# A change to a kernel

A Trainium2 kernel in raw Bass. Each change is traced through the code before it is run; then its result is given, and at the end why.

## The inputs

The reference program's inputs, by name, type and shape:

~~~text
r_x_dense: float32 [512, 13]
r_x_sparse: int32 [512, 26]
L0_rec_emb_tables: float32 [26, 12500, 32]
L0_rec_lin_tables: float32 [26, 12500]
L0_rec_W0: float32 [845, 1024]
L0_rec_b0: float32 [1024]
L0_rec_W1: float32 [1024, 512]
L0_rec_b1: float32 [512]
L0_rec_W2: float32 [512, 256]
L0_rec_b2: float32 [256]
L0_rec_Wout: float32 [256, 1]
L0_rec_bout: float32 [1]
~~~

## The kernel

This version passes the check below.

~~~python
from contextlib import ExitStack
import concourse.bass as bass
from concourse import mybir
ALU = mybir.AluOpType
ACT = mybir.ActivationFunctionType
AX = mybir.AxisListType
F32 = mybir.dt.float32
I32 = mybir.dt.int32
U8 = mybir.dt.uint8
P = 128
BLOCK = 32
BANK = 512
QUADS = 6
SLICES = QUADS + 1
TAIL_SLICE = QUADS
BLOCKS = 16
RING = 4
LAST_CHUNKS = ((0, 3), (3, 4))
FILLED = range(3, 15)
WHOLE = range(5)
QUARTERS = P // BLOCK
BY_ROW = ((4, 7), (4, 11), (4, 15))
LOADED = 32
BATCHES = len(BY_ROW) * P // LOADED
SP_ROWS = [(unit * P + a, n) for unit in range(3) for a, n in ((0, 32), (32, 32), (64, 32))]
ACT_ROWS = {2 * n + 1: [(n // 2 * P + 96 + n % 2 * 16, 16)] for n in range(6)}
def slice_order(b):
    early = [q for q in range(QUADS) if (q, b) in BY_ROW]
    return [TAIL_SLICE] + early + [q for q in range(QUADS) if q not in early]
def slices_before(b):
    return 1 + sum((q, b) in BY_ROW for q in range(QUADS))
def gather_order():
    order = [(TAIL_SLICE, 0)]
    for b in range(BLOCKS):
        if b % 2 == 1 and b != BLOCKS - 1:
            order.append((TAIL_SLICE, b // 2 + 1))
        order += [(q, b) for q in range(QUADS) if (q, b) not in BY_ROW]
    return order
def deepfm(nc, table, cyclic, first_slots, slots, single_slots, w0, w1, w2, dense_t, columns, spreads, out):
    rows, ROW = table.shape
    D = ROW - 1
    BATCH = out.shape[0]
    EXTRA = dense_t.shape[0]
    IN, H1 = w0.shape
    H2, H3 = w2.shape
    PAIR = P // 2
    TAIL = PAIR + EXTRA
    FEATURES = (IN - EXTRA) // D
    VOCAB = rows // FEATURES
    PAIRS = BLOCKS // 2
    FIRST = first_slots.shape[2]
    GATHERS = FIRST + slots.shape[2]
    ROW_BYTES = 4 * ROW
    M1, M2, M3 = H1 // P, H2 // P, H3 // P
    assert BATCH == BLOCKS * BLOCK and D == BLOCK and QUADS * P + TAIL == IN and H3 == 2 * P
    BOUT, SEL = 0, 1
    COLUMNS = columns.shape[1]
    with ExitStack() as ctx:
        def sb(name, shape, dt=F32):
            return ctx.enter_context(nc.sbuf_tensor(name, shape, dt))
        def ps(name, shape):
            return ctx.enter_context(nc.psum_tensor(name, shape, F32))
        def sem(name):
            return ctx.enter_context(nc.semaphore(name))
        slot = [sb("first_slot", [P, 2, FIRST], I32), sb("slot", [P, 2, GATHERS - FIRST], I32)]
        low = sb("low", [P, GATHERS])
        row_id = sb("row_id", [P, GATHERS], I32)
        single_slot = sb("single_slot", [BATCHES, 3, LOADED], I32)
        single_wrap = sb("single_wrap", [BATCHES, LOADED])
        single_wrapped = sb("single_wrapped", [BATCHES, LOADED])
        single_low = sb("single_low", [BATCHES, LOADED])
        first_byte = sb("first_byte", [BATCHES, LOADED], I32)
        quad_rows = sb("quad_rows", [P, QUADS, BLOCKS, ROW])
        pair_rows = sb("pair_rows", [P, PAIRS, ROW])
        x_t = sb("x_t", [P, SLICES, BATCH])
        w0_sb = sb("w0_sb", [P, SLICES, H1])
        w1_sb = sb("w1_sb", [P, M1, H2])
        w2_sb = sb("w2_sb", [P, M2, H3])
        col = sb("col", [P, COLUMNS])
        weight = sb("weight", [P, 1])
        warm = sb("warm", [1, 1])
        quad_squares = sb("quad_squares", [P, BLOCKS, QUADS, D])
        pair_squares = sb("pair_squares", [P, PAIRS, D])
        quad_sq = sb("quad_sq", [P, BLOCKS])
        pair_sq = sb("pair_sq", [P, PAIRS])
        quad_lin = sb("quad_lin", [P, BLOCKS])
        part = sb("part", [P, BLOCKS])
        pair_part = sb("pair_part", [P, PAIRS])
        emb_sum = sb("emb_sum", [P, BATCH])
        spread = sb("spread", [P, (H3 + H2 + H3) // QUARTERS])
        zero_row = sb("zero_row", [1, P])
        zero_id = sb("zero_id", [P, 1], I32)
        unread = sb("unread", [P, ROW])
        r1 = sb("r1", [P, BLOCKS, H1 // QUARTERS])
        r2 = sb("r2", [P, BLOCKS, H2 // QUARTERS])
        h1_t = sb("h1_t", [P, BLOCKS, M1, BLOCK])
        h2_t = sb("h2_t", [P, BLOCKS, M2, BLOCK])
        r3 = sb("r3", [P, BLOCKS, H3 // QUARTERS])
        dnn = sb("dnn", [P, BLOCKS])
        s_sq = sb("s_sq", [P, BATCH])
        probs = sb("probs", [1, BATCH])
        ps1 = ps("ps1", [P, M1 // 2, 2, BANK // 2])
        ps2 = ps("ps2", [P, M2 // 2, 2, BANK // 2])
        ps3 = ps("ps3", [P, M3, BANK // 2])
        ps_row = ps("ps_row", [P, BANK])
        slot_loaded = [sem(f"slot_loaded{n}") for n in range(2)]
        single_slot_loaded = sem("single_slot_loaded")
        single_step = sem("single_step")
        first_bytes_ready = sem("first_bytes_ready")
        row_landed = [sem(f"row_landed{n}") for n in range(len(BY_ROW))]
        col_loaded = sem("col_loaded")
        dense_loaded = sem("dense_loaded")
        w0_loaded = [sem(f"w0_loaded{k}") for k in range(SLICES)]
        w1_loaded = [sem(f"w1_loaded{k}") for k in range(2)]
        w2_loaded = sem("w2_loaded")
        warm_set = sem("warm_set")
        id_step = sem("id_step")
        ids_ready = sem("ids_ready")
        stored = sem("stored")
        weight_set = sem("weight_set")
        zeroed = sem("zeroed")
        zero_row_set = sem("zero_row_set")
        zero_id_set = sem("zero_id_set")
        unread_gathered = sem("unread_gathered")
        spread_loaded = sem("spread_loaded")
        opened = sem("opened")
        l1_biased = sem("l1_biased")
        l2_biased = sem("l2_biased")
        pair_gathered = [sem(f"pair_gathered{n}") for n in range(BLOCKS // 2)]
        gathered = [[sem(f"gathered{b}_{q}") for q in range(QUADS)] for b in range(RING)]
        x_ready = [sem(f"x_ready{b}") for b in range(BLOCKS)]
        l0_done = sem("l0_done")
        r1_ready = sem("r1_ready")
        h1_t_ready = sem("h1_t_ready")
        l1_done = sem("l1_done")
        r2_ready = sem("r2_ready")
        h2_t_ready = sem("h2_t_ready")
        l2_done = sem("l2_done")
        dnn_ready = sem("dnn_ready")
        emb_step = sem("emb_step")
        emb_ready = sem("emb_ready")
        squares_ready = sem("squares_ready")
        lin_ready = sem("lin_ready")
        pair_part_ready = sem("pair_part_ready")
        part_ready = sem("part_ready")
        part_full = sem("part_full")
        s_done = sem("s_done")
        s_sq_ready = sem("s_sq_ready")
        logit_done = sem("logit_done")
        probs_ready = sem("probs_ready")
        l0_whole = [ps1[:, 2 * n, :, :].rearrange("p a b -> p (a b)")[:, 0:H1 // QUARTERS] for n in range(2)]
        l0_split = [[ps1[:, 2 * n + half, 0, 0:P] for half in range(2)] for n in range(2)]
        def l0_halves(n):
            if n in WHOLE:
                return [l0_whole[n % 2][:, half * P:(half + 1) * P] for half in range(2)]
            return l0_split[n % 2]
        l1_out = ps2[:, 0, 0, 0:H2 // QUARTERS]
        l2_out = ps2[:, 1, 0, 0:H3 // QUARTERS]
        out_weight = spread[:, 0:H3 // QUARTERS]
        l1_bias = spread[:, H3 // QUARTERS:(H3 + H2) // QUARTERS]
        l2_bias = spread[:, (H3 + H2) // QUARTERS:]
        s_out = ps3[0:BLOCK, 0, 0:D]
        row_out = ps_row[0:1, 0:BLOCK]
        cols = [slice(b * BLOCK, (b + 1) * BLOCK) for b in range(BLOCKS)]
        block = ctx.enter_context(nc.Block())
        table_bytes = table.rearrange("a b -> (a b)").bitcast(U8)
        def fetch_rows(queue, engine, first, count):
            batch, at = divmod(first, LOADED)
            queue.wait_ge(first_bytes_ready, 1)
            _, bytes_ = nc.values_load_multi_w_load_instructions(
                first_byte[batch:batch + 1, at:at + count], engines=[engine], min_val=0,
                max_val=(rows - 1) * ROW_BYTES,
                skip_runtime_bounds_check_because="VectorE has clamped these rows into the table")
            for single, byte in enumerate(bytes_, first):
                unit, p = divmod(single, P)
                q, b = BY_ROW[unit]
                queue.dma_start(quad_rows[p:p + 1, q, b, :].bitcast(U8),
                                table_bytes[bass.ds(byte, ROW_BYTES)].rearrange("(a b) -> a b", a=1)
                                ).then_inc(row_landed[unit], 16)
        @block.sync
        def _(sp):
            sp.dma_start(slot[0][:], first_slots).then_inc(slot_loaded[0], 16)
            sp.dma_start(single_slot[:], single_slots).then_inc(single_slot_loaded, 16)
            sp.dma_start(slot[1][:], slots).then_inc(slot_loaded[1], 16)
            for first, count in SP_ROWS:
                fetch_rows(sp, mybir.EngineType.SP, first, count)
            whole = out.rearrange("(a b) -> a b", a=1)
            last = (BLOCKS - 1) * BLOCK
            sp.wait_ge(probs_ready, BLOCKS - 1)
            sp.dma_start(whole[:, 0:last], probs[:, 0:last]).then_inc(stored, 16)
            sp.wait_ge(probs_ready, BLOCKS)
            sp.dma_start(whole[:, last:], probs[:, last:]).then_inc(stored, 16)
            sp.wait_ge(stored, 32)
        @block.gpsimd
        def _(pool):
            def gather(done, dst, at):
                pool.indirect_dma_start(
                    out=dst, out_offset=None, in_=cyclic,
                    in_offset=bass.IndirectOffsetOnAxis(ap=row_id[:, at:at + 1], axis=0),
                ).then_inc(done, 16)
            pool.wait_ge(zero_id_set, 1)
            pool.indirect_dma_start(out=unread[:], out_offset=None, in_=cyclic,
                                    in_offset=bass.IndirectOffsetOnAxis(ap=zero_id[:], axis=0)
                                    ).then_inc(unread_gathered, 16)
            pool.wait_ge(ids_ready, 1)
            for at, (k, b) in enumerate(gather_order()):
                if at == FIRST:
                    pool.wait_ge(ids_ready, 2)
                if k == TAIL_SLICE:
                    gather(pair_gathered[b], pair_rows[:, b, :], at)
                else:
                    if k == 0 and b >= RING:
                        pool.wait_ge(x_ready[b - RING], SLICES)
                    gather(gathered[b % RING][k], quad_rows[:, k, b, :], at)
            pool.wait_ge(unread_gathered, 16)
        @block.vector
        def _(dve):
            nc.vector.memset(zero_id[:], 0).then_inc(zero_id_set, 1)
            nc.vector.memset(warm[:], 0.0).then_inc(warm_set, 1)
            nc.vector.memset(weight[:], 0.5).then_inc(weight_set, 1)
            nc.vector.memset(zero_row[:], 0.0).then_inc(zero_row_set, 1)
            def row_ids(piece, some):
                raw, second = slot[piece][:, 0, :], slot[piece][:, 1, :]
                dve.wait_ge(slot_loaded[piece], 16)
                nc.vector.scalar_tensor_tensor(low[:, some], raw, float(VOCAB - 1), second, ALU.min, ALU.add
                                               ).then_inc(id_step, 1)
                dve.wait_ge(id_step, piece + 1)
                nc.vector.scalar_tensor_tensor(row_id[:, some], second, -float(VOCAB), low[:, some], ALU.add, ALU.max
                                               ).then_inc(ids_ready, 1)
            row_ids(0, slice(0, FIRST))
            raw, row0, byte0 = (single_slot[:, n, :] for n in range(3))
            dve.wait_ge(single_slot_loaded, 16)
            nc.vector.tensor_scalar(single_wrap[:], raw, 0.0, float(VOCAB), ALU.is_lt, ALU.mult).then_inc(single_step, 1)
            nc.vector.scalar_tensor_tensor(single_low[:], raw, float(VOCAB - 1), row0, ALU.min, ALU.add
                                           ).then_inc(single_step, 1)
            dve.wait_ge(single_step, 2)
            nc.vector.tensor_tensor(single_wrapped[:], single_wrap[:], single_low[:], ALU.add).then_inc(single_step, 1)
            dve.wait_ge(single_step, 3)
            nc.vector.scalar_tensor_tensor(first_byte[:], single_wrapped[:], float(ROW_BYTES), byte0, ALU.mult, ALU.max
                                           ).then_inc(first_bytes_ready, 1)
            row_ids(1, slice(FIRST, GATHERS))
            nc.vector.memset(s_sq[:], 0.0).then_inc(zeroed, 1)
            def turn_quads(n, places):
                for i in places:
                    q = slice_order(n)[i]
                    if (q, n) in BY_ROW:
                        dve.wait_ge(row_landed[BY_ROW.index((q, n))], P * 16)
                    else:
                        before = sum((q, b) not in BY_ROW for b in range(n % RING, n, RING))
                        dve.wait_ge(gathered[n % RING][q], before * 16 + 16)
                    nc.vector.transpose(x_t[:, q, cols[n]], quad_rows[:, q, n, 0:D]
                                        ).then_inc(x_ready[n], 1)
            def sum_linear(n):
                nc.vector.tensor_reduce(quad_lin[:, n:n + 1], quad_rows[:, :, n:n + 1, D].rearrange("p q n -> p n q"),
                                        AX.X, ALU.add).then_inc(lin_ready, 1)
            def sum_block(n):
                dve.wait_ge(x_ready[n], SLICES)
                nc.vector.tensor_reduce(emb_sum[:, cols[n]],
                                        x_t[:, 0:QUADS, cols[n]].rearrange("p q b -> p b q"),
                                        AX.X, ALU.add).then_inc(emb_step, 1)
                sum_linear(n)
                dve.wait_ge(emb_step, n + 1)
                nc.vector.tensor_tensor(emb_sum[0:PAIR, cols[n]], emb_sum[0:PAIR, cols[n]],
                                        x_t[0:PAIR, TAIL_SLICE, cols[n]], ALU.add).then_inc(emb_ready, 1)
            def reopen_l2(n):
                dve.wait_ge(dnn_ready, n)
                nc.vector.tensor_copy(l2_out, l2_bias).then_inc(l2_biased, 1)
            def finish_part(n):
                half, pair = n % 2, n // 2
                rows_ = slice(half * PAIR, (half + 1) * PAIR)
                dve.wait_ge(lin_ready, n + 1)
                dve.wait_ge(squares_ready, n + 1)
                nc.vector.scalar_tensor_tensor(part[:, n:n + 1], quad_sq[:, n:n + 1], -0.5, quad_lin[:, n:n + 1],
                                               ALU.mult, ALU.add).then_inc(part_ready, 1)
                if half == 0:
                    nc.vector.scalar_tensor_tensor(pair_part[:, pair:pair + 1], pair_sq[:, pair:pair + 1], -0.5,
                                                   pair_rows[:, pair, D:D + 1], ALU.mult, ALU.add
                                                   ).then_inc(pair_part_ready, 1)
                dve.wait_ge(part_ready, n + 1)
                dve.wait_ge(pair_part_ready, n // 2 + 1)
                nc.vector.tensor_tensor(part[rows_, n:n + 1], part[rows_, n:n + 1], pair_part[rows_, pair:pair + 1],
                                        ALU.add).then_inc(part_full, 1)
            def turn_pair(n):
                dve.wait_ge(pair_gathered[n // 2], 16)
                for h in range(2):
                    nc.vector.transpose(x_t[0:PAIR, TAIL_SLICE, cols[n + h]],
                                        pair_rows[h * PAIR:(h + 1) * PAIR, n // 2, 0:D]
                                        ).then_inc(x_ready[n + h], 1)
            turn_pair(0)
            turn_quads(0, range(1, SLICES))
            dve.wait_ge(spread_loaded, 16)
            dve.wait_ge(opened, 2)
            nc.vector.tensor_copy(l1_out, l1_bias).then_inc(l1_biased, 1)
            nc.vector.tensor_copy(l2_out, l2_bias).then_inc(l2_biased, 1)
            for n in range(BLOCKS):
                more = n + 1 < BLOCKS
                last = not more
                early = slices_before(n + 1)
                if early > 1:
                    turn_quads(n + 1, range(1, early))
                if last:
                    sum_linear(n)
                for part_ in range(4 if last else 2):
                    wide = H1 // QUARTERS // (4 if last else 2)
                    piece = slice(part_ * wide, (part_ + 1) * wide)
                    half = part_ // 2 if last else part_
                    dve.wait_ge(l0_done, 2 * n + half + 1)
                    nc.vector.tensor_scalar(r1[:, n, piece], l0_halves(n)[half][:, part_ * wide % P:part_ * wide % P + wide],
                                            0.0, None, ALU.max).then_inc(r1_ready, 1)
                    dve.wait_ge(r1_ready, 2 * n + part_ + 1)
                    nc.vector.transpose(h1_t[:, n, part_ * wide // BLOCK:(part_ + 1) * wide // BLOCK, :],
                                        r1[:, n, piece].rearrange("p (c i) -> p c i", i=BLOCK)
                                        ).then_inc(h1_t_ready, 1)
                if n > 0:
                    if more:
                        reopen_l2(n)
                    finish_part(n - 1)
                if more:
                    if n % 2 == 0 and n + 2 < BLOCKS:
                        turn_pair(n + 2)
                    turn_quads(n + 1, [early])
                if more:
                    sum_block(n)
                    turn_quads(n + 1, [early + 1])
                dve.wait_ge(l1_done, n + 1)
                for part_, (first, end) in enumerate(LAST_CHUNKS if last else ((0, M2),)):
                    piece = slice(first * BLOCK, end * BLOCK)
                    nc.vector.tensor_scalar(r2[:, n, piece], l1_out[:, piece], 0.0, None, ALU.max).then_inc(r2_ready, 1)
                    dve.wait_ge(r2_ready, n + part_ + 1)
                    nc.vector.transpose(h2_t[:, n, first:end, :],
                                        r2[:, n, piece].rearrange("p (c i) -> p c i", i=BLOCK)
                                        ).then_inc(h2_t_ready, 1)
                if more:
                    nc.vector.tensor_copy(l1_out, l1_bias).then_inc(l1_biased, 1)
                    turn_quads(n + 1, [early + 2])
                else:
                    finish_part(n)
                dve.wait_ge(l2_done, n + 1)
                nc.vector.scalar_tensor_tensor(r3[:, n, :], l2_out, 0.0, out_weight, ALU.max, ALU.mult,
                                               accum_out=dnn[:, n:n + 1]).then_inc(dnn_ready, 1)
                if more:
                    turn_quads(n + 1, range(early + 3, SLICES - 1))
                    if n + 2 == BLOCKS:
                        reopen_l2(n + 1)
                    turn_quads(n + 1, [SLICES - 1])
        @block.tensor
        def _(pe):
            def quarter(weights, j):
                return weights.rearrange("p (c j i) -> p j c i", j=QUARTERS, i=BLOCK)[:, j]
            def in_quarter(ps_, j):
                return ps_[j * BLOCK:(j + 1) * BLOCK, :].rearrange("p (c i) -> p c i", i=BLOCK)
            def fill(n, k, bank):
                nc.tensor.matmul(ps1[0:BLOCK, bank, 1, 0:P], x_t[:, k, cols[n]], w0_sb[:, k, 0:P],
                                 start=True, stop=True, skip_group_check=True)
            def l0_slices(n, places):
                for i in places:
                    k = slice_order(n)[i]
                    rows_ = TAIL if k == TAIL_SLICE else P
                    if n == 0:
                        pe.wait_ge(w0_loaded[k], 16)
                    if n in FILLED and i >= SLICES - 3:
                        fill(n, slice_order(n)[i - 1], 2 * ((n + 1) % 2))
                    pe.wait_ge(x_ready[n], i + 1)
                    if n in WHOLE:
                        for j in range(QUARTERS):
                            mm = nc.tensor.matmul(in_quarter(l0_whole[n % 2], j), x_t[0:rows_, k, cols[n]],
                                                  quarter(w0_sb[0:rows_, k, :], j),
                                                  start=(i == 0), stop=(i == SLICES - 1), skip_group_check=True)
                        if i == SLICES - 1:
                            mm.then_inc(l0_done, 2)
                        continue
                    for half in range(2):
                        some = slice(half * M1 // 2, (half + 1) * M1 // 2)
                        for j in range(QUARTERS):
                            mm = nc.tensor.matmul(in_quarter(l0_halves(n)[half], j), x_t[0:rows_, k, cols[n]],
                                                  quarter(w0_sb[0:rows_, k, :], j)[:, some],
                                                  start=(i == 0), stop=(i == SLICES - 1), skip_group_check=True)
                        if i == SLICES - 1:
                            mm.then_inc(l0_done, 1)
            def open_sums():
                pe.wait_ge(zero_row_set, 1)
                for out_ in (l1_out, l2_out):
                    width = out_.shape[1]
                    for j in range(QUARTERS):
                        mm = nc.tensor.matmul(out_[j * BLOCK:(j + 1) * BLOCK, :], zero_row[:, 0:BLOCK],
                                              zero_row[:, 0:width], start=True, stop=False, skip_group_check=True)
                    mm.then_inc(opened, 1)
            def l1_all(n):
                pe.wait_ge(l1_biased, n + 1)
                for c in range(M1):
                    if n == 0 and c % (M1 // 2) == 0:
                        pe.wait_ge(w1_loaded[c // (M1 // 2)], 16)
                    turned = M1 // (4 if n == BLOCKS - 1 else 2)
                    if c % turned == 0:
                        pe.wait_ge(h1_t_ready, 2 * n + c // turned + 1)
                    for j in range(QUARTERS):
                        mm = nc.tensor.matmul(in_quarter(l1_out, j), h1_t[:, n, c, :],
                                              quarter(w1_sb[:, c, :], j), start=False, stop=(c == M1 - 1),
                                              skip_group_check=True)
                mm.then_inc(l1_done, 1)
            def l2_all(n):
                pe.wait_ge(l2_biased, n + 1)
                if n == 0:
                    pe.wait_ge(w2_loaded, 16)
                starts = [first for first, _ in LAST_CHUNKS] if n == BLOCKS - 1 else [0]
                for c in range(M2):
                    if c in starts:
                        pe.wait_ge(h2_t_ready, n + starts.index(c) + 1)
                    for j in range(QUARTERS):
                        mm = nc.tensor.matmul(in_quarter(l2_out, j), h2_t[:, n, c, :],
                                              quarter(w2_sb[:, c, :], j), start=False, stop=(c == M2 - 1),
                                              skip_group_check=True)
                mm.then_inc(l2_done, 1)
            def sum_features(n):
                pe.wait_ge(emb_ready, n + 1)
                nc.tensor.matmul(s_out, col[:, SEL:SEL + BLOCK], emb_sum[:, cols[n]], start=True, stop=True
                                 ).then_inc(s_done, 1)
            def sum_slices(n, places):
                for i in places:
                    k = slice_order(n)[i]
                    rows_ = PAIR if k == TAIL_SLICE else P
                    if i == 0:
                        pe.wait_ge(s_sq_ready, n)
                    mm = nc.tensor.matmul(s_out, col[0:rows_, SEL:SEL + BLOCK], x_t[0:rows_, k, cols[n]],
                                          start=(i == 0), stop=(i == SLICES - 1), skip_group_check=True)
                    if i == SLICES - 1:
                        mm.then_inc(s_done, 1)
            def logits(n):
                if n > 0:
                    pe.wait_ge(probs_ready, n)
                pe.wait_ge(part_full, n + 1)
                nc.tensor.matmul(row_out, part[:, n:n + 1], col[:, SEL:SEL + BLOCK],
                                 start=True, stop=False, skip_group_check=True)
                pe.wait_ge(s_sq_ready, n + 1)
                nc.tensor.matmul(row_out, weight[:], s_sq[:, cols[n]], start=False, stop=False,
                                 skip_group_check=True)
                pe.wait_ge(dnn_ready, n + 1)
                nc.tensor.matmul(row_out, dnn[:, n:n + 1], col[:, SEL:SEL + BLOCK],
                                 start=False, stop=True, skip_group_check=True).then_inc(logit_done, 1)
            open_sums()
            pe.wait_ge(dense_loaded, 16)
            pe.wait_ge(col_loaded, 16)
            pe.wait_ge(weight_set, 1)
            l0_slices(0, range(SLICES))
            for n in range(BLOCKS):
                more = n + 1 < BLOCKS
                early = slices_before(n + 1)
                if more:
                    l0_slices(n + 1, range(early))
                l1_all(n)
                if more:
                    l0_slices(n + 1, range(early, early + 2))
                if n > 0:
                    logits(n - 1)
                if more:
                    sum_features(n)
                else:
                    sum_slices(n, range(SLICES - 2, SLICES))
                l2_all(n)
                if n + 2 == BLOCKS:
                    sum_slices(n + 1, range(early + 2))
                    l0_slices(n + 1, [early + 2])
                    sum_slices(n + 1, [early + 2])
                    l0_slices(n + 1, range(early + 3, SLICES))
                elif more:
                    l0_slices(n + 1, range(early + 2, SLICES))
            logits(BLOCKS - 1)
        @block.scalar
        def _(act):
            act.wait_ge(slot_loaded[0], 16)
            act.dma_start(x_t[PAIR:TAIL, TAIL_SLICE, :], dense_t).then_inc(dense_loaded, 16)
            act.dma_start(w0_sb[0:TAIL, TAIL_SLICE, :], w0[QUADS * P:IN, :]).then_inc(w0_loaded[TAIL_SLICE], 16)
            act.dma_start(col[:], columns).then_inc(col_loaded, 16)
            for k in range(QUADS):
                act.dma_start(w0_sb[:, k, :], w0[k * P:k * P + P, :]).then_inc(w0_loaded[k], 16)
            act.dma_start(spread[:], spreads).then_inc(spread_loaded, 16)
            w1_rows = w1.rearrange("(m p) n -> p m n", p=P)
            half = M1 // 2
            for n in range(2):
                act.dma_start(w1_sb[:, n * half:(n + 1) * half, :], w1_rows[:, n * half:(n + 1) * half, :]
                              ).then_inc(w1_loaded[n], 16)
            act.dma_start(w2_sb[:], w2.rearrange("(m p) n -> p m n", p=P)).then_inc(w2_loaded, 16)
            def sigmoid(n):
                act.wait_ge(logit_done, n + 1)
                nc.scalar.activation(probs[:, cols[n]], row_out, ACT.Sigmoid,
                                     bias=col[0:1, BOUT:BOUT + 1]).then_inc(probs_ready, 1)
            act.wait_ge(warm_set, 1)
            nc.scalar.activation(warm[:], warm[:], ACT.Sigmoid)
            act.wait_ge(col_loaded, 16)
            for n in range(BLOCKS):
                act.wait_ge(x_ready[n], SLICES)
                if n % 2 == 0:
                    nc.scalar.activation(pair_squares[:, n // 2, :], pair_rows[:, n // 2, 0:D], ACT.Square,
                                         accum_out=pair_sq[:, n // 2:n // 2 + 1])
                nc.scalar.activation(quad_squares[:, n], quad_rows[:, :, n, 0:D], ACT.Square,
                                     accum_out=quad_sq[:, n:n + 1]).then_inc(squares_ready, 1)
                if n == 0:
                    for first, count in ACT_ROWS.get(n, []):
                        fetch_rows(act, mybir.EngineType.Activation, first, count)
                    act.wait_ge(zeroed, 1)
                else:
                    sigmoid(n - 1)
                act.wait_ge(s_done, n + 1)
                nc.scalar.activation(s_sq[0:BLOCK, cols[n]], s_out, ACT.Square).then_inc(s_sq_ready, 1)
                for first, count in ACT_ROWS.get(n, []) if n > 0 else []:
                    fetch_rows(act, mybir.EngineType.Activation, first, count)
            sigmoid(BLOCKS - 1)
def kernel(r_x_dense, r_x_sparse, L0_rec_emb_tables, L0_rec_lin_tables, L0_rec_W0, L0_rec_b0,
           L0_rec_W1, L0_rec_b1, L0_rec_W2, L0_rec_b2, L0_rec_Wout, L0_rec_bout):
    import numpy as np
    import concourse.bacc as bacc
    from concourse.bass_utils import run_bass_kernel_spmd
    emb, lin = np.asarray(L0_rec_emb_tables), np.asarray(L0_rec_lin_tables)
    features, vocab, d = emb.shape
    batch = r_x_sparse.shape[0]
    per_quad = P // BLOCK
    blocks = batch // BLOCK
    table = np.concatenate([emb, lin[:, :, None]], axis=2).reshape(features * vocab, d + 1)
    def by_gather(x):
        x = x.reshape(blocks, BLOCK, features).transpose(0, 2, 1)
        columns = []
        for k, b in gather_order():
            if k == TAIL_SLICE:
                columns.append(x[2 * b:2 * b + 2, QUADS * per_quad:, :].reshape(P))
            else:
                columns.append(x[b, k * per_quad:(k + 1) * per_quad, :].reshape(P))
        return np.stack(columns, axis=1)
    first_row = np.broadcast_to(np.arange(0, features * vocab, vocab, dtype=np.int32), (batch, features))
    second_copy = 2 * first_row + np.int32(vocab)
    slots = np.stack([by_gather(np.asarray(r_x_sparse)), by_gather(second_copy)], axis=1)
    first = 2 * QUADS + 2
    cyclic = np.concatenate([table.reshape(features, vocab, d + 1)] * 2, axis=1).reshape(2 * features * vocab, d + 1)
    def by_row(x):
        x = x.reshape(blocks, BLOCK, features).transpose(0, 2, 1)
        return np.concatenate([x[b, q * per_quad:(q + 1) * per_quad, :].reshape(P) for q, b in BY_ROW])
    row_bytes = 4 * (d + 1)
    single_slots = np.stack([by_row(np.asarray(r_x_sparse)).reshape(BATCHES, LOADED),
                             by_row(first_row).reshape(BATCHES, LOADED),
                             by_row(first_row * np.int32(row_bytes)).reshape(BATCHES, LOADED)], axis=1)
    def spread(x):
        return np.repeat(np.asarray(x).reshape(-1, per_quad, BLOCK).transpose(1, 0, 2).reshape(per_quad, -1), BLOCK, axis=0)
    bout = np.broadcast_to(np.asarray(L0_rec_bout).reshape(1, 1), (P, 1))
    sel = np.tile(np.eye(BLOCK, dtype=np.float32), (per_quad, per_quad))
    columns = np.concatenate([bout, sel], axis=1)
    dense = np.asarray(r_x_dense)
    arrays = {
        "table": table, "cyclic": cyclic, "first_slots": slots[:, :, :first], "slots": slots[:, :, first:], "single_slots": single_slots,
        "w0": np.concatenate([np.asarray(L0_rec_W0), np.asarray(L0_rec_b0)[None, :]], axis=0),
        "w1": np.asarray(L0_rec_W1), "w2": np.asarray(L0_rec_W2),
        "dense_t": np.concatenate([dense.T, np.ones((1, batch), dense.dtype)], axis=0), "columns": columns,
        "spreads": np.concatenate([spread(L0_rec_Wout), spread(L0_rec_b1), spread(L0_rec_b2)], axis=1),
    }
    arrays = {k: np.ascontiguousarray(a) for k, a in arrays.items()}
    nc = bacc.Bacc("TRN2", target_bir_lowering=False, num_devices=1)
    args = [nc.dram_tensor(k, a.shape, mybir.dt.from_np(a.dtype), kind="ExternalInput").ap()
            for k, a in arrays.items()]
    out = nc.dram_tensor("out", (batch,), F32, kind="ExternalOutput").ap()
    deepfm(nc, *args, out)
    r = run_bass_kernel_spmd(nc, [arrays], core_ids=[0])
    return r.results[0]["out"]
~~~

## The check

Each version is built for the chip and then run in the instruction-level simulator with its race detector on. The run must end, and the outputs must be finite and agree with the reference within bounds. A version can fail by a data race, a semaphore race, a deadlock, NaN or inf, wrong values, a read of memory that it has not written, or a refusal by the build. The simulator fills memory that was never written with NaN and refuses most reads of bytes that still belong to an earlier tile.

## Change 1, to the kernel above

~~~diff
--- before.py
+++ after.py
@@ -450,20 +450,18 @@
                 l1_all(n)
                 if more:
                     l0_slices(n + 1, range(early, early + 2))
-                if n > 0:
+                if n > 0 and n + 2 != BLOCKS:
                     logits(n - 1)
                 if more:
                     sum_features(n)
                 else:
-                    sum_slices(n, range(SLICES - 2, SLICES))
+                    sum_slices(n, range(3, SLICES))
                 l2_all(n)
+                if more:
+                    l0_slices(n + 1, range(early + 2, SLICES))
                 if n + 2 == BLOCKS:
-                    sum_slices(n + 1, range(early + 2))
-                    l0_slices(n + 1, [early + 2])
-                    sum_slices(n + 1, [early + 2])
-                    l0_slices(n + 1, range(early + 3, SLICES))
-                elif more:
-                    l0_slices(n + 1, range(early + 2, SLICES))
+                    logits(n - 1)
+                    sum_slices(n + 1, range(3))
             logits(BLOCKS - 1)
         @block.scalar
         def _(act):
@@ -498,7 +496,10 @@
                     for first, count in ACT_ROWS.get(n, []):
                         fetch_rows(act, mybir.EngineType.Activation, first, count)
                     act.wait_ge(zeroed, 1)
-                else:
+                elif n + 2 < BLOCKS:
+                    sigmoid(n - 1)
+                elif n + 1 == BLOCKS:
+                    sigmoid(n - 2)
                     sigmoid(n - 1)
                 act.wait_ge(s_done, n + 1)
                 nc.scalar.activation(s_sq[0:BLOCK, cols[n]], s_out, ACT.Square).then_inc(s_sq_ready, 1)
~~~

### Trace

1. The diff, hunk by hunk.
 - PE loop: `if n > 0 and n + 2 != BLOCKS` skips `logits(n - 1)` at n=14 in its old place. This touches `ps_row`, `logit_done` and waits on `probs_ready`, `part_full`, `s_sq_ready`, `dnn_ready`.
 - PE loop, n=15: `sum_slices(n, range(3, SLICES))` replaces the last two slices. It touches `s_out` (ps3) and `s_done`.
 - PE loop, n=14 after `l2_all`: `l0_slices(15, range(early + 2, SLICES))` runs as one piece, then `logits(13)`, then `sum_slices(15, range(3))`. It touches ps1, `ps_row`, `s_out`.
 - ACT loop: no sigmoid at n=14; at n=15 `sigmoid(13)` then `sigmoid(14)`. It touches `probs`, `row_out`, `probs_ready`.

2. PE order around the end. `slices_before(15)` = 1 + 1 = 2, since (4, 15) is in `BY_ROW`. For n=13: `l0_slices(14, [0])`, `l1_all(13)`, `l0_slices(14, 1..2)`, `logits(12)`, `sum_features(13)`, `l2_all(13)`, `l0_slices(14, 3..6)`. For n=14: `l0_slices(15, 0..1)`, `l1_all(14)`, `l0_slices(15, 2..3)`, `sum_features(14)`, `l2_all(14)`, `l0_slices(15, 4..6)`, `logits(13)`, `sum_slices(15, 0..2)`. For n=15: `l1_all(15)`, `logits(14)`, `sum_slices(15, 3..6)`, `l2_all(15)`, then `logits(15)`.

3. Is the split sum of block 15 complete? Places 0..2 and 3..6 cover all seven. `start=(i == 0)` falls on the first and `stop=(i == SLICES - 1)` on the last. Between them PE writes `ps_row` and ps2, not ps3, so the partial sum keeps its bits. x_t for places 0..6 of block 15 was already waited for by `l0_slices(15, ...)`, whose last wait is `x_ready[15]` ≥ 7. This closes.

4. Can the ACT reorder deadlock? At n=14 ACT waits `x_ready[14]` ≥ 7, then `s_done` ≥ 15, which `sum_features(14)` gives, then raises `s_sq_ready` to 15. At n=15 it waits `x_ready[15]` ≥ 7, `logit_done` ≥ 14 from `logits(13)`, `logit_done` ≥ 15 from `logits(14)`, and `s_done` ≥ 16. On PE, `logits(13)` needs `probs_ready` ≥ 13, raised by `sigmoid(12)` at ACT n=13. `sum_slices(15, 0)` needs `s_sq_ready` ≥ 15, raised at ACT n=14. `logits(14)` needs `probs_ready` ≥ 14 from `sigmoid(13)`, which needs only `logits(13)`.

5. The vector side of the same question. `logits(14)` needs `part_full` ≥ 15 from `finish_part(14)` at DVE n=15, which needs `squares_ready` ≥ 15, given at ACT n=14. It comes after the layer-0 work of block 15, which waits for `l0_done` ≥ 31 and 32, both given before `logits(13)`. `finish_part(15)` needs `squares_ready` ≥ 16 at ACT n=15, before both sigmoids. `logits(15)` needs `probs_ready` ≥ 15 from `sigmoid(14)`. No cycle is found.

6. `row_out` reuse. `logits(13)` overwrites what `sigmoid(12)` read, and `pe.wait_ge(probs_ready, n)` with n=13 closes it. `logits(14)` waits 14, after the read in `sigmoid(13)`. `logits(15)` waits 15. The SP store of columns 0:480 waits `probs_ready` ≥ 15, and all 15 sigmoids are issued in order. This closes.

7. `s_out` reuse is the remaining place. `sum_features(n)` waits only `pe.wait_ge(emb_ready, n + 1)` and then writes `s_out` with `start=True`. The reader is ACT: `nc.scalar.activation(s_sq[0:BLOCK, cols[n]], s_out, ACT.Square).then_inc(s_sq_ready, 1)`. At a middle trip, n=8, `logits(7)` runs just before and waits `s_sq_ready` ≥ 8, so the read of block 7's sum has finished. At n=13, `logits(12)` waits `s_sq_ready` ≥ 13, covering block 12's read. At n=14 the old `logits(13)` supplied `s_sq_ready` ≥ 14; now it follows `sum_features(14)`. The strongest such wait PE has passed is 13. What then orders ACT's read for block 13 before the overwrite?

8. Test through `emb_ready` ≥ 15. It comes from DVE `sum_block(14)`. Before it DVE waits, of ACT's semaphores, `squares_ready` ≥ 14 in `finish_part(13)`. ACT at n=13 issues that square first, then `sigmoid(12)`, then waits `s_done` ≥ 14 and reads `s_out`. So `squares_ready` = 14 lies before the read. `squares_ready` = 15 would lie after it, but DVE waits for that only at n=15.

9. Test the other routes out of ACT. `probs_ready` = 13 (from `sigmoid(12)`) precedes the read, and PE has waited only for 12 at that point. The `row_landed` DMAs from ACT are issued at odd n up to 11 (`2 * n + 1` for n in 0..5), so block 15's rows prove at most that `s_sq` of block 11 was issued. Weight loads are earlier still. Pool waits only for `x_ready`, `ids_ready` and the unread gather, and brings nothing from ACT at n=13. `dnn_ready`, `h1_t_ready` and `l1_biased` come from DVE, which has no wait on `s_sq_ready`.

10. Thus the PE write in `sum_features(14)` and the ACT read of the same `s_out` bytes for block 13 have no ordering chain. ACT usually reads early, because `l2_all(13)` and much else lies between, but that is timing only. The Trainium skill page "PSUM — Partial Sum Buffer" says a TensorE write and a ScalarE access in one bank and quadrant at once raise a collision, and asks for a semaphore guard by bank. Here the guard was removed.

11. Does the block 15 sum have the same hole? `sum_slices` has `pe.wait_ge(s_sq_ready, n)` with n=15 at place 0, so ACT's read for block 14 is covered. Only the block 13 to block 14 handover is exposed.

12. Layer 0 of block 15 uses ps1 banks 2 and 3. `15 in FILLED` is false, so no filler matmul is added, and moving the slices earlier than `sum_slices` leaves its waits on `x_ready[15]` intact. The old readers of these banks finished before `h1_t_ready` let `l1_all(13)` through. This closes.

13. Weighing: values would most likely be right in timing, and no deadlock or illegal operand appears. The missing order on `s_out` is present on every schedule and is what a race detector looks for. The forecast is a data race on ps3 between `sum_features(14)` and the Square activation of block 13.

Verdict before the run: it fails with a data race (chance of passing: 5 in 100).

### Result

The version failed with a data race.

~~~text
PsumBankConflict: PSUM bank conflict (core 0): PE WRITE(ps3) and the earlier Activation READ(ps3) both use PSUM bank 6, partitions 0-31, and nothing orders them: the earlier instruction is Activation instruction #158 and engine PE is only synchronized with Activation instructions through #156.
Prior Instruction I-4304 : ACT Activation wait:S[s_done]>=14 out=[dt.float32@s_sq_set+416:[[512, 32], [1, 32]]] in=[dt.float32@ps3_set:[[512, 32], [1, 32]], 0, 1, 0] func=ActivationFunctionType.Square  update:S[s_sq_ready]++1
Current Instruction I-3765 :  PE Matmult wait:S[emb_ready]>=15 out=[dt.float32@ps3_set:[[512, 32], [1, 32]]] in=[dt.float32@emb_sum_set+448:[[512, 128], [1, 32]], dt.float32@col_set+1:[[129, 128], [1, 32]]] start_tensor_calc=True stop_tensor_calc=True tile_size=(128, 32) tile_position=(0, 0)  update:S[s_done]++1
~~~

## Trying a fix

Step 7 found this fault: the message's PE write, waiting for `emb_ready` ≥ 15, is `sum_features(14)`; ACT #158, waiting for `s_done` ≥ 14, is block 13's Square. PE is synchronized only through #156. The repair is to supply `s_sq_ready` ≥ 14 without moving `logits(13)` back.

~~~diff
--- before.py
+++ after.py
@@ -451,5 +451,7 @@
                 if more:
                     l0_slices(n + 1, range(early, early + 2))
-                if n > 0 and n + 2 != BLOCKS:
+                if n + 2 == BLOCKS:
+                    pe.wait_ge(s_sq_ready, n)
+                elif n > 0:
                     logits(n - 1)
                 if more:
~~~

The wait for `s_sq_ready` ≥ 14 puts block 13's Square before `sum_features(14)` overwrites `s_out`. It cannot close a cycle: that Square needs `sigmoid(12)`, fed by `logits(12)`, and `s_done` ≥ 14, both issued by PE at n=13. The fifteenth increment needs `sum_features(14)`, so it follows the wait. The later handovers keep their `s_sq_ready` and `probs_ready` guards. A second fault hidden by the first remains the main risk, and looks small. Chance of passing: 91 in 100.

The patched version passed the check.

The pass confirms, in the simulator, that waiting for `s_sq_ready` ≥ 14 orders block 13's read before `sum_features(14)` and closes no cycle; the patched version was not run on a chip. The patch cures the fault. `logits(13)` and both sigmoids stay where the change put them; given up is PE's freedom to run `sum_features(14)`, and what follows it on the PE queue, before that read has ended. For n from 1 to 13 `logits(n - 1)` still stands ahead of `sum_features(n)`, and `sum_slices` has its own wait, so no other handover of `s_out` needs mending.

## Why change 1 failed

The rule comes from the message: a PE write and an Activation read of one PSUM bank and the same partitions need an order. `sum_features` has no wait of its own for the reader of `s_out`. Before the change, `logits(13)` stood just ahead of it and asked for `s_sq_ready` ≥ 14 through its `pe.wait_ge(s_sq_ready, n + 1)`.

A chip is exposed too: a late read would take block 14's sums. Whether the timing meets there is not run.

The trace in hindsight. The trace's forecast was right. Steps 7 and 8 decided it, with the pair and the `squares_ready` bound that the message bears out.

Two side claims are false. Step 9: "Pool waits only for `x_ready`, `ids_ready` and the unread gather"; Pool also has `pool.wait_ge(zero_id_set, 1)`, a VectorE increment that brings nothing from Activation's block 13. Step 4: `sigmoid(13)` "needs only `logits(13)`"; on Activation it also stands behind `x_ready[15]` ≥ 7 and, at n=14, `s_done` ≥ 15. Both come without `logits(14)`, so no cycle follows.

Step 10's "ACT usually reads early" is a guess at timing. The patched version's pass settles the deadlock doubts of steps 4 and 5, the `row_out` reuse of step 6, and the `s_out` handover to block 15 in step 11, for the simulator.

To carry over. When a block of matmuls is moved later on the PE queue, list the waits inside it and check whether any matmul that now runs ahead of the block writes a PSUM bank and quadrant where only those waits ordered another engine's earlier access.
